# A change to a kernel

A Trainium2 kernel in Tile. Each change is traced through the code before it is run; then its result is given, and at the end why.

## The kernel

This version passes the check below. Parts that the changes do not touch are left out, as marked.

~~~python
from contextlib import ExitStack
import concourse.bass as bass
import concourse.tile as tile
from concourse import mybir
from concourse._compat import with_exitstack
F32 = mybir.dt.float32
BF = mybir.dt.bfloat16
I32 = mybir.dt.int32
AF = mybir.ActivationFunctionType
ALU = mybir.AluOpType
AX = mybir.AxisListType
PSUM = bass.MemoryType.PSUM
DRAM = bass.MemoryType.DRAM
HEADS = 8
DIM = 16
SCALE = 0.25
EPS = 1e-5
SLOPE = 0.1
FAR = 1e30
@with_exitstack
def general_path(ctx: ExitStack, tc: tile.TileContext, x, src, dst, edge_attr,
                              edge_weight, Wq, bq, Wk, bk, Wv, bv, Wo, bo, lam, out):
    nc = tc.nc
    N, F = x.shape
    E = src.shape[0]
    P = 128
    NH = -(-N // P)
    NREST = N - (NH - 1) * P
    NPART, NFIN = 14, 7
    assert F == P and NH % NPART == 0 and NH % NFIN == 0
    J = E // P
    EREST = E - J * P
    B = 4
# ... lines 34 to 38 left out
    R = 32
    LOG, ATT, DST = 24, 24, 25
    consts = ctx.enter_context(tc.tile_pool(name="consts", bufs=1))
    dram = ctx.enter_context(tc.tile_pool(name="dram", bufs=1, space=DRAM))
    q_table = dram.tile([NH * P, F], F32, name="q_table")
# ... lines 44 to 47 left out
    ident = consts.tile([P, P], F32, name="ident")
    nc.vector.tensor_scalar(ident, jp, 0.0, None, op0=ALU.is_equal)
# ... lines 50 to 52 left out
    nc.vector.tensor_scalar(ident_hi, ident, float(P), None, op0=ALU.mult)
    earlier = consts.tile([P, P], F32, name="earlier")
    nc.vector.tensor_scalar(earlier, jp, 0.0, None, op0=ALU.is_lt)
    later = consts.tile([P, P], F32, name="later")
    nc.vector.tensor_scalar(later, jp, 0.0, None, op0=ALU.is_gt)
    slots = consts.tile([P, P], BF, name="slots")
    nc.gpsimd.iota(slots, pattern=[[1, P]], base=0, channel_multiplier=0,
                   allow_small_or_imprecise_dtypes=True)
# ... lines 61 to 67 left out
    end = consts.tile([P, NH], F32, name="end")
# ... lines 69 to 72 left out
    for lo in range(0, NH, NPART):
# ... lines 74 to 77 left out
    wk = consts.tile([P, F], F32, name="wk")
# ... lines 79 to 87 left out
    with tc.tile_pool(name="wload", bufs=2) as wload, \
            tc.tile_pool(name="wps", bufs=2, space=PSUM) as wps:
# ... lines 90 to 95 left out
    edges = tc.alloc_tile_pool(name="edges", bufs=1)
# ... lines 97 to 101 left out
    att = edges.tile([P, J + 1], F32, name="att")
# ... lines 103 to 105 left out
    with tc.tile_pool(name="prep", bufs=1) as prep:
        nc.vector.memset(dst_i[:, J:], 0)
        per_edge(dst, dst_i)
        part = prep.tile([P, J + 1], I32, name="part")
# ... lines 110 to 112 left out
        part = prep.tile([P, J + 1], I32, name="part2")
        nc.vector.tensor_single_scalar(part, dst_i, 7, op=ALU.logical_shift_right)
# ... lines 115 to 135 left out
    with tc.tile_pool(name="node", bufs=2) as node, \
            tc.tile_pool(name="node_ps", bufs=2, space=PSUM) as node_ps, \
            tc.tile_pool(name="hist", bufs=4) as hist, \
            tc.tile_pool(name="hist_ps", bufs=1, space=PSUM) as hist_ps:
        for lo in range(0, NH, NPART):
# ... lines 141 to 176 left out
        before = hist.tile([P, 1], F32, name="before", bufs=1)
        nc.vector.tensor_copy(before, before_ps)
        nc.vector.tensor_scalar(end, upto, before, None, op0=ALU.add)
        nc.vector.tensor_sub(start, end, degree)
    def to_rows(pool, at, shape, name):
# ... lines 182 to 192 left out
    with tc.tile_pool(name="work", bufs=3) as work, \
            tc.tile_pool(name="tables", bufs=3) as tables, \
            tc.tile_pool(name="edge_ps", bufs=1, space=PSUM) as edge_ps:
        whole = edge_attr[:J * P, :].rearrange("(p j) f -> p j f", p=P)
        table = start
        for j, nb, p in groups:
            ea = work.tile([P, B, F], F32, name="ea", bufs=4)
# ... lines 200 to 203 left out
            qq = work.tile([P, B, 2, F], F32, name="qq", bufs=4)
            for b in range(nb):
                for i, idx in ((0, src_i), (1, dst_i)):
                    nc.gpsimd.indirect_dma_start(
                        out=qq[:p, b, i, :], out_offset=None, in_=q_table,
                        in_offset=bass.IndirectOffsetOnAxis(ap=idx[:p, j + b:j + b + 1], axis=0))
# ... lines 210 to 225 left out
            at = work.tile([P, 2, B], F32, name="at")
# ... lines 227 to 230 left out
                same = work.tile([P, P], F32, name="same", bufs=2)
# ... lines 232 to 243 left out
            eT_ps = edge_ps.tile([P, B, P], F32, name="eT_ps", bufs=2)
            for b in range(nb):
                nc.tensor.transpose(eT_ps[:, b, :p], ea[:p, b, :], ident[:p, :p])
            eT = work.tile([P, B, P], F32, name="eT", bufs=2)
            nc.scalar.copy(eT[:, :nb, :p], eT_ps[:, :nb, :p])
            k_ps = edge_ps.tile([P, B, F], F32, name="k_ps", bufs=2)
# ... lines 250 to 252 left out
            prod = work.tile([P, B, 3, F], F32, name="prod", bufs=2)
# ... lines 254 to 256 left out
            line = work.tile([P, B, R], F32, name="line")
# ... lines 258 to 270 left out
    W = 512
    NB = W // P
    lists = ordered.rearrange("(g s e c) r -> s e g (c r)", g=4, s=NS, e=P)
    kept = states.rearrange("(g s e c) r -> s e g c r", g=4, s=NS, e=P)
    with tc.tile_pool(name="scan", bufs=2) as scan, \
            tc.tile_pool(name="scan_ps", bufs=2, space=PSUM) as scan_ps, \
            tc.tile_pool(name="back_ps", bufs=2, space=PSUM) as back_ps:
        last_d, last_m, last_den, last_num = None, None, None, None
        for s in range(NS):
            ls = scan.tile([P, 4, C, R], F32, name="ls", bufs=3)
            nc.sync.dma_start(ls.rearrange("p g c r -> p g (c r)"), lists[s])
            for c0 in range(0, C, NB):
# ... lines 283 to 289 left out
                l_ps = scan_ps.tile([P, W], F32, name="l_ps")
# ... lines 291 to 308 left out
                far = scan.tile([P, W], F32, name="far")
# ... lines 310 to 338 left out
    with tc.tile_pool(name="ends", bufs=1) as ends, \
            tc.tile_pool(name="fin", bufs=2) as fin, \
            tc.tile_pool(name="fin_ps", bufs=2, space=PSUM) as fin_ps:
# ... lines 342 to 344 left out
        some = ends.tile([P, NH], F32, name="some")
        nc.vector.tensor_scalar(some, degree, 0.0, None, op0=ALU.is_gt)
# ... lines 347 to 355 left out
        rows = to_rows(ends, spot, [P, 4, NH], "rows")
        for lo in range(0, NH, NFIN):
            st = fin.tile([P, NFIN, 4, 3 * R], F32, name="st", bufs=3)
            for i in range(NFIN):
                for g in range(4):
                    nc.gpsimd.indirect_dma_start(
                        out=st[:, i, g, :], out_offset=None, in_=states,
                        in_offset=bass.IndirectOffsetOnAxis(ap=rows[:, g, lo + i:lo + i + 1], axis=0))
            part = slice(lo, lo + NFIN)
# ... lines 365 to 374 left out
            for g in range(4):
                w_g = fin.tile([P, NFIN, LOG], F32, name="w_g")
                nc.vector.tensor_sub(w_g, st[:, :, g, 0:LOG], top)
                nc.scalar.activation(w_g, w_g, AF.Exp, scale=SCALE)
                for i in range(2):
                    part_g = st[:, :, g, (i + 1) * R:(i + 1) * R + LOG]
# ... lines 381 to 391 left out
            nc.vector.tensor_mul(score, score,
                                 some[:, part, None].to_broadcast([P, NFIN, HEADS]))
            h = fin.tile([P, NFIN, F], F32, name="h")
            nc.vector.tensor_mul(h.rearrange("p n (h d) -> p (n h) d", d=DIM),
                                 v_sb[:, part, :].rearrange("p n (h d) -> p (n h) d", d=DIM),
                                 score.rearrange("p n h -> p (n h)")[:, :, None]
                                 .to_broadcast([P, NFIN * HEADS, DIM]))
            y = fin.tile([P, NFIN, F], F32, name="y")
            for i in range(0, NFIN, B):
                nb = min(B, NFIN - i)
                h_ps = fin_ps.tile([P, B, P], F32, name="h_ps")
                for b in range(nb):
                    nc.tensor.transpose(h_ps[:, b, :], h[:, i + b, :], ident)
                hT = fin.tile([P, B, P], F32, name="hT")
                nc.scalar.copy(hT[:, :nb], h_ps[:, :nb])
# ... lines 407 to 411 left out
                nc.scalar.copy(o[:, :nb], o_ps[:, :nb])
# ... lines 413 to 420 left out
def ordered_path(ctx: ExitStack, tc: tile.TileContext, flag, x, src, dst, edge_attr, edge_weight,
                 Wq, bq, Wk, bk, Wv, bv, Wo, bo, lam, out):
    nc = tc.nc
    N, F = x.shape
    E = src.shape[0]
    P = 128
    NI = -(-N // P)
    NP = P * NI
    BE, JN = 512, 4
    NB = -(-E // BE)
    S = 5
    T = (NB + S - 1) // S
    G = T - 1
    RB = 4
    RW = NB // RB
    RC = RB * BE
    EL = E - (NB - 1) * BE
    assert S * G + 1 == NB and NB % RB == 0 and EL % JN == 0
    W = 42
    K3 = 3 * W
    H3 = 3 * HEADS
    R = S * H3
    HEAD = 64
# ... lines 444 to 448 left out
    START, RATE, NEAR = round(G * BE * N / E), BE * N // E, 90
# ... lines 450 to 453 left out
    def stored_at(u):
        of = parts_of(u)
        t = -(-(UN * (u + 1) + NEAR - START * of[0]) // RATE)
        return t + 2 if len(of) == 1 and t < T else None
    dram = ctx.enter_context(tc.tile_pool(name="dram", bufs=1, space=DRAM))
    q_table = dram.tile([NP, F], F32, name="q_table")
    q3_table = dram.tile([3 * NP, F], BF, name="q3_table")
    rel_d = dram.tile([NB, BE], BF, name="rel_d")
    far_d = dram.tile([NB * BE + JN], BF, name="far_d")
    sums = [dram.tile([NP, 2, 2 * H3], F32, name=f"sums{i}") for i in range(S)]
    consts = ctx.enter_context(tc.tile_pool(name="consts", bufs=1))
    jp = consts.tile([P, P], I32, name="jp")
    nc.gpsimd.iota(jp, pattern=[[1, P]], base=0, channel_multiplier=-1)
    ident = consts.tile([P, P], F32, name="ident")
    nc.vector.tensor_scalar(ident, jp, 0.0, None, op0=ALU.is_equal)
# ... lines 469 to 473 left out
    nc.vector.tensor_reduce(third, threes, AX.X, ALU.add)
    before = consts.tile([P, 1], F32, name="before")
    nc.vector.tensor_scalar(before, third, -1.0, None, op0=ALU.mult)
    ones3 = consts.tile([3, P], BF, name="ones3")
    nc.vector.memset(ones3, 1.0)
    eps = consts.tile([P, 1], F32, name="eps")
    nc.vector.memset(eps, EPS)
    wq, wv, wk, wo = [consts.tile([P, F], F32, name=n) for n in ("wq", "wv", "wk", "wo")]
    b3 = consts.tile([3, 3, F], BF, name="b3")
    bv3, bk3, bo3 = [b3[:, i, None, :].to_broadcast([3, JN, F]) for i in range(3)]
# ... lines 484 to 486 left out
    blank = jp.bitcast(F32)[:, :2 * 2 * H3]
    nc.vector.memset(blank, 0.0)
    src_i = consts.tile([P, NB, JN], I32, name="src_i")
    att_t = consts.tile([P, NB, JN], F32, name="att_t")
    K4 = 1 + S * JN
    shows = consts.tile([K4, JN, S, W], BF, name="shows")
    ends_t = [consts.tile([K4, P], BF, name=f"ends_t{i}") for i in range(2)]
    for to in ends_t:
        nc.vector.memset(to[0:1, :], 1.0)
# ... lines 496 to 502 stand in the diff
    pinned = {}
    def pin(inst):
        engine = str(inst.ins.engine)
        if engine in pinned:
            tc.add_manual_dep(inst.ins, pinned[engine], mybir.DependencyInfo(
                mybir.DependencyClass.NoSync, mybir.DependencyReason.DATA), reason="in order")
        pinned[engine] = inst.ins.name
        return inst
    def rows_in(to, t, q):
        top, cut = (RW - 1) * RC, 96
        pin(q.dma_start(to[0:cut, :], t[:cut * RC].rearrange("(r c) -> r c", c=RC)))
        pin(q.dma_start(to[cut:RW - 1, :], t[cut * RC:top].rearrange("(r c) -> r c", c=RC)))
        pin(q.dma_start(to[RW - 1:RW, :E - top], t[None, top:E]))
    qqs, st, eas, behind, base_v = {}, {}, {}, {}, {}
    def block_rows(t):
        lo = t if t < G else t - 1
        return lo, slice(0, S * G) if t < G else slice(1, S * G + 1)
    def fetch(t):
# ... lines 521 to 560 stand in the diff
                    tc.add_manual_dep(rows.ins, behind[g - LOOK, j], mybir.DependencyInfo(
# ... lines 562 to 567 stand in the diff
        to = to.rearrange("p (u k) f -> p u (k f)", k=2)
        full = min(lo + n, NU - 1) - lo
        if full < n:
            nc.gpsimd.memset(to[96:, full:, :], 0.0)
            pin(q.dma_start(to[:LAST, full, :],
                            x[(NU - 1) * 2 * P:, :].rearrange("(p k) f -> p (k f)", k=2)))
        pin(q.dma_start(to[:, :full, :], units(x, lo, full, F)))
    with tc.tile_pool(name="prep", bufs=1) as prep, \
            tc.tile_pool(name="node", bufs=2) as node, \
            tc.tile_pool(name="prep_ps", bufs=2, space=PSUM) as prep_ps, \
            tc.tile_pool(name="node_ps", bufs=3, space=PSUM) as node_ps:
        lam_sb = prep.tile([RW, 1], F32, name="lam_sb")
        pin(nc.sync.dma_start(lam_sb, lam[None, :].to_broadcast([RW, 1])))
        w_in = prep.tile([P, 4, F], F32, name="w_in")
        pin(nc.sync.dma_start(w_in[:, 0, :], Wq))
        src_r = prep.tile([RW, RC], I32, name="src_r", tag="step")
# ... lines 584 to 586 left out
        dst_r = prep.tile([RW, RC + 2], I32, name="dst_r")
# ... lines 588 to 591 left out
        for lo, hi in zip(LOADS, LOADS[1:]):
            nodes_in(xq[:, 2 * lo:2 * hi, :], lo, hi - lo, nc.sync)
            if lo == 0:
                pin(nc.sync.dma_start(bq_all, bq[None, :].to_broadcast([P, F])))
        rows_in(src_r, src, nc.sync)
        rows_in(weight, edge_weight.rearrange("e o -> (e o)"), nc.sync)
        rows_in(dst_r[:, 1:RC + 1], dst, nc.sync)
        pin(nc.gpsimd.dma_start(dst_r[1:, 0:1], dst[RC - 1:(RW - 1) * RC:RC, None]))
        pin(nc.gpsimd.dma_start(dst_r[:RW - 1, RC + 1:], dst[RC:(RW - 1) * RC + 1:RC, None]))
        b_row = prep.tile([1, 3, F], F32, name="b_row")
        for i, b in enumerate((bv, bk, bo)):
            pin(nc.sync.dma_start(b_row[:, i, :], b[None, :]))
        due = prep.tile([1, T, S], F32, name="due")
        nc.gpsimd.iota(due, pattern=[[RATE, T], [START, S]], base=0, channel_multiplier=0,
# ... lines 606 to 609 left out
        for s in range(S):
            at = s * G * BE
            pin(nc.sync.dma_start(bases[:, :, s:s + 1], dst[None, at:at + G * BE + 1:BE, None]))
            n = min(T, (E - at - HEAD) // BE + 1)
            pin(nc.sync.dma_start(heads[:, :n, s:s + 1],
                                  dst[None, at + HEAD - 1:at + (n - 1) * BE + HEAD:BE, None]))
            n = min(T, (E - at) // BE)
            pin(nc.sync.dma_start(tops[:, :n, s:s + 1],
                                  dst[None, at + BE - 1:at + (n - 1) * BE + BE:BE, None]))
        pin(nc.sync.dma_start(tops[:, T - 1:, S - 1:S], dst[None, E - 1:E, None]))
        for i, w in enumerate((Wv, Wk, Wo)):
            pin(nc.gpsimd.dma_start(w_in[:, i + 1, :], w))
        lam_v = nc.values_load(lam_sb[0:1, 0:1].bitcast(I32))
        with tc.If(lam_v != 0x3F800000):
            nc.gpsimd.tensor_tensor(weight, weight, lam_sb.to_broadcast([RW, RC]), op=ALU.pow)
# ... lines 625 to 633 left out
        def turn_edges(of, to, which=range(RB)):
            cols = of.rearrange("r (a p j) -> r a j p", a=RB, j=JN)
            for a in which:
                t_ps = prep_ps.tile([P, JN, RW], F32, name="t_ps")
                for j in range(JN):
                    pin(nc.tensor.transpose(t_ps[:, j, :], cols[:, a, j, :], ident[:RW, :RW]))
# ... lines 640 to 644 left out
        def of_tile():
            return prep.tile([P, RC], BF, name="of", bufs=2)[:RW]
# ... lines 647 to 655 left out
        def edges_3():
            of = got["cuts"] = of_tile()
            pin(nc.gpsimd.tensor_scalar(of, got["step"][:, :RC], 0.0, -FAR, op0=ALU.is_gt, op1=ALU.mult))
            base_c = prep.tile([RW, RB], F32, name="base_c")
            pin(nc.vector.tensor_copy(base_c, dst_f[:, 1:RC + 1:BE]))
            for a in range(RB):
                part = rel[:, a * BE:(a + 1) * BE]
                pin(nc.vector.tensor_scalar(part, part, base_c[:, a:a + 1], 1.0, op0=ALU.subtract,
                                            op1=ALU.add))
# ... lines 665 to 667 left out
        def edges_4():
            pin(nc.sync.dma_start(far_d[:NB * BE].rearrange("(r c) -> r c", c=RC), got["cuts"]))
            pin(nc.sync.dma_start(far_d[None, NB * BE:], got["cuts"][0:1, 0:JN]))
            pin(nc.sync.dma_start(rel_d.rearrange("(r a) e -> r a e", a=RB), got["rel_b"]))
        def edges_5():
            bad = got["bad"] = prep.tile([RW, 1], F32, name="bad")
            pin(nc.vector.tensor_reduce(bad, got["step"][:, :RC], AX.X, ALU.min))
        def turn_w(i, to):
            w_ps = prep_ps.tile([P, F], F32, name="t_ps")
            pin(nc.tensor.transpose(w_ps, w_in[:, i, :], ident))
            pin(nc.scalar.copy(to, w_ps))
        def turn_ws():
            for i, to in ((1, wv), (2, wk), (3, wo)):
                turn_w(i, to)
        def biases():
            terms = prep.tile([1, 3, 3, F], BF, name="terms", tag="terms")
# ... lines 684 to 688 left out
            for i in range(3):
                pin(nc.sync.dma_start(b3[i:i + 1], terms[:, i]))
# ... lines 691 to 704 left out
        def scale(lo, hi, total, sq):
            of = inv[:, lo:hi]
            pin(nc.scalar.activation(of, sq, AF.Sqrt, bias=eps, scale=1.0 / F))
# ... lines 708 to 714 left out
        def rectify(g):
            for i in tiles_of(g):
                pin(nc.scalar.activation(xq[:, i, :], xq[:, i, :], AF.Relu, bias=shift[:, i:i + 1],
                                         scale=inv[:, i:i + 1]))
        def turn_h(g):
            n = len(tiles_of(g))
            h_ps = node_ps.tile([P, JN, P], F32, name="h_ps")
            for b, i in enumerate(tiles_of(g)):
                pin(nc.tensor.transpose(h_ps[:, b, :], xq[:, i, :], ident))
            hT = hTs[g] = node.tile([P, JN, P], F32, name="hT", bufs=2)
            pin(nc.scalar.copy(hT[:, :n], h_ps[:, :n]))
        def nodes_q(g):
# ... lines 727 to 732 left out
            pin(nc.vector.tensor_add(q, q_ps[:, :n], bq_all[:, None, :].to_broadcast([P, n, F])))
            pin(nc.sync.dma_start(units(q_table, g * 2, n // 2, F),
                                  q.rearrange("p (u k) f -> p u (k f)", k=2)))
            del hTs[g]
        q3s = {}
        def terms_q(g):
            if g < GN:
                n = len(tiles_of(g))
                q = xq[:, g * JN:g * JN + n, :]
                q3 = node.tile([P, JN, 3, F], BF, name="q3", bufs=4)
                q3 = q3s[g] = q3[:, :n]
                pin(nc.scalar.copy(q3[:, :, 0, :], q))
                pin(nc.vector.tensor_sub(q, q, q3[:, :, 0, :]))
            if g > 0:
# ... lines 747 to 749 left out
                pin(nc.scalar.copy(q3[:, :, 1, :], q))
# ... lines 751 to 757 left out
        parts = [(2 * lo, 2 * hi) for lo, hi in zip(LOADS, LOADS[1:])]
# ... lines 759 to 762 left out
        def ready(upto):
            while measured and measured[0][0] < (upto + 1) * JN:
                scale(*measured.pop(0))
        measure(1)
        ready(1)
        for g in range(-2, GN):
            if g + 2 < GN:
                rectify(g + 2)
            if 0 <= g + 1 < GN:
                turn_h(g + 1)
            if g >= 0:
                nodes_q(g)
            ready(g + 4)
# ... lines 776 to 785 stand in the diff
            if g == 3:
                fetch(0)
            if g == 2:
                edges_5()
        bad = got["bad"]
        found = prep.tile([1, 8], F32, name="found")
        bad_ps = prep_ps.tile([1, P], F32, name="t_ps")
        pin(nc.tensor.transpose(bad_ps[:, :RW], bad, ident[:RW, :RW]))
        nc.vector.tensor_reduce(found[:, 0:1], bad_ps[:, :RW], AX.X, ALU.min)
        nc.vector.tensor_scalar(found[:, 0:1], found[:, 0:1], 0.0, None, op0=ALU.is_lt)
        base_f = prep.tile([1, T, S], F32, name="base_f", tag="terms")
# ... lines 797 to 801 left out
        nc.vector.tensor_sub(head_f[:, 1:], head_f[:, 1:], top_f[:, :T - 1])
        nc.vector.tensor_reduce(found[:, 6:7], head_f[:, 1:].rearrange("o t s -> o (t s)"), AX.X, ALU.min)
        nc.vector.tensor_scalar(found[:, 6:7], found[:, 6:7], 0.5, None, op0=ALU.is_lt)
        nc.vector.tensor_sub(top_f, top_f, base_f)
        nc.vector.tensor_reduce(found[:, 1:2], top_f.rearrange("o t s -> o (t s)"), AX.X, ALU.max)
# ... lines 807 to 809 left out
        nc.vector.tensor_reduce(found[:, 2:3], halo[:, 1:S], AX.X, ALU.max)
        nc.vector.tensor_sub(halo[:, 0:S - 2], base_f[:, 1, 2:S], base_f[:, 0, 1:S - 1])
        nc.vector.tensor_scalar(halo[:, 0:S - 2], halo[:, 0:S - 2], float(W) - 0.5, None, op0=ALU.is_lt)
        nc.vector.tensor_reduce(found[:, 3:4], halo[:, 0:S - 2], AX.X, ALU.max)
        far = top_f
        nc.vector.tensor_sub(far, base_f, due)
        nc.vector.tensor_reduce(found[:, 4:5], far, AX.XY, ALU.min)
        nc.vector.tensor_scalar(found[:, 4:5], found[:, 4:5], -float(NEAR), None, op0=ALU.is_lt)
        nc.vector.tensor_reduce(found[:, 5:6], far[:, 0:2], AX.XY, ALU.max)
        nc.vector.tensor_scalar(found[:, 5:6], found[:, 5:6], float(NEAR), None, op0=ALU.is_gt)
        nc.vector.tensor_reduce(found[:, 7:8], found[:, 0:7], AX.X, ALU.max)
        nc.vector.tensor_copy(flag, found[:, 7:8])
    fin = ctx.enter_context(tc.tile_pool(name="fin", bufs=2))
# ... lines 823 to 830 left out
    class Nodes:
# ... lines 832 to 835 left out
        def load_x(self, to=None):
            self.x = fin.tile([P, JN, F], F32, name="x_in", bufs=5) if to is None else to
            for i, u in enumerate(self.of):
                unit_in(self.x[:, 2 * i:2 * i + 2, :], u)
        def load_sums(self, to=None, more=None):
            self.ab = fin.tile([P, JN, 2, 2 * H3], F32, name="ab", bufs=3) if to is None else to
            self.more = []
            for i, u in enumerate(self.of):
                both = slice(2 * i, 2 * i + 2)
                of = parts_of(u)
                def rows(s):
                    return (sums[s][u * UN:(u + 1) * UN].rearrange("(p k) i c -> p k (i c)", p=P))
                pin(nc.sync.dma_start(self.ab[:, both].rearrange("p k i c -> p k (i c)"), rows(of[0])))
                if len(of) > 1:
                    pin(nc.scalar.dma_start(more[:, both].rearrange("p k i c -> p k (i c)"), rows(of[1])))
                    self.more.append((self.ab[:, both], more[:, both]))
        def normalize(self, lo, hi):
            if lo == 0 and self.h is None:
                self.h = fin.tile([P, JN, F], F32, name="h", bufs=4)
            for b in range(lo, min(hi, self.n)):
                n = 2 * self.of[b // 2] + b % 2
                pin(nc.scalar.activation(self.h[:, b, :], self.x[:, b, :], AF.Relu,
                                         bias=shift[:, n:n + 1], scale=inv[:, n:n + 1]))
# ... lines 859 to 861 left out
        def scores(self):
            n = self.n
            pin(nc.vector.tensor_add(self.ab[:, :n, 0, :], self.ab[:, :n, 0, :], self.ab[:, :n, 1, :]))
            den, num = self.ab[:, :n, 0, 0:H3], self.ab[:, :n, 0, H3:]
# ... lines 866 to 871 left out
        def turn(self, to):
            for b in range(self.n):
                pin(nc.tensor.transpose(to[:, b, :], self.h[:, b, :], ident))
            if self.hT is None:
                self.hT = fin.tile([P, JN, P], F32, name="hT")
            pin(nc.scalar.copy(self.hT[:, :self.n], to[:, :self.n]))
        def product(self, to, bias, w):
            pin(nc.tensor.matmul(to[:, :self.n, :], ones3, bias[:, :self.n, :], start=True, stop=False))
# ... lines 880 to 882 left out
        def project_v(self, to):
            self.held = to
            self.product(to, bv3, wv)
        def weigh(self, to):
            pin(nc.vector.tensor_mul(
                self.h[:, :self.n, :].rearrange("p n (h d) -> p (n h) d", d=DIM),
                to[:, :self.n, :].rearrange("p n (h d) -> p (n h) d", d=DIM),
                self.score[:, :self.n, :].rearrange("p n h -> p (n h)")[:, :, None]
                .to_broadcast([P, self.n * HEADS, DIM])))
        def project_o(self, to):
# ... lines 893 to 895 left out
            self.held = to
            pin(nc.scalar.activation(o, to[:, :n], AF.Copy, scale=SLOPE))
        def add_x(self, engine):
            n, to = self.n, self.held
# ... lines 900 to 902 left out
        def store(self):
            for i, u in enumerate(self.of):
# ... lines 905 to 910 left out
    pairs, todo = {}, sorted((stored_at(u), u) for u in range(NU) if stored_at(u) is not None)
    for t in range(0, T - 1, 2):
        if len(todo) > 1 and todo[1][0] <= t:
            pairs[t] = Nodes([todo.pop(0)[1], todo.pop(0)[1]])
    rest = [u for _, u in todo] + [u for u in range(NU) if stored_at(u) is None]
    rest = [Nodes(rest[i:i + 2]) for i in range(0, len(rest), 2)]
# ... lines 917 to 924 stand in the diff
                d = st[g // S]["relb"][:, g % S, :]
                pin(nc.scalar.activation(d, d, AF.Abs, bias=before[:K3]))
                pin(nc.scalar.activation(oh, d, AF.Relu, bias=1.0, scale=-1.0))
# ... lines 928 to 980 stand in the diff
                head = st[t - 1]["head"] = scan.tile([R, HEAD], F32, name="head")
                pin(nc.vector.tensor_tensor_scan(head[:, ::-1], d["far"][:, HEAD:0:-1],
# ... lines 983 to 1010 stand in the diff
            pin(nc.sync.dma_start(ends[1:, :], rel_d[part].rearrange("(s b) (j p) -> s b j p", b=G, j=JN)
                                  [:, at, :, :]))
        def show_ends(t):
            sel = st[t]["sel"] = work.tile([P, JN, S, W], F32, name="sel")
            for i in range(0, JN, 2):
                d = small([P, 2, S, W], "d_ps")
                pin(nc.tensor.matmul(d.rearrange("p j s w -> p (j s w)"), ends_t[t % 2],
                                     shows[:, i:i + 2].rearrange("k j s w -> k (j s w)"),
                                     start=True, stop=True))
                pin(nc.scalar.activation(sel[:, i:i + 2], d, AF.Abs))
            pin(nc.scalar.activation(sel, sel, AF.Relu, bias=1.0, scale=-1.0))
# ... lines 1022 to 1033 stand in the diff
            d["rows"] = rows
        def put_rows(t):
            for i, (lo, own) in enumerate(trios):
                for k in own:
                    s = lo + k
                    first = 1 if t == 0 and s > 0 else 0
                    upto = 1 if t == T - 1 and s < S - 1 else W
                    pin(nc.sync.dma_start(
                        sums[s][first:NP][bass.ds(base_v[t][s], upto - first), t % 2, :],
                        st[t]["rows"][k * W + first:k * W + upto, i, k, :]))
            del st[t], base_v[t]
        def later(f, t):
            if 0 <= t < T:
                f(t)
        def nodes_before(t, s):
            new, old = pairs.get(t - t % 2), pairs.get(t - t % 2 - 2)
            if new and t % 2 == 1 and s == 4:
                new.project_v(small([P, JN, F], "node_ps"))
            if old and t % 2 == 0 and s == 4:
                old.project_o(small([P, JN, F], "node_ps"))
        def nodes_between(t, s):
# ... lines 1055 to 1065 left out
            if new and not even and s == 1:
                new.turn(small([P, JN, P], "node_ps"))
            if new and not even and s == 4:
                new.weigh(new.held)
            if old and even and s == (1 if t < T else 2):
                old.turn(small([P, JN, P], "node_ps"))
            if old and even and s == 4:
# ... lines 1073 to 1088 stand in the diff
                    of.load_x(to)
                if at == begin + 2:
                    of.normalize(0, 4)
                if at == (begin + 3 if r < 4 else LOOK + 3):
# ... lines 1093 to 1099 stand in the diff
        fetch(1)
        fetch_rows(1)
        one_hots(0)
        turn(0)
        spread_q(0)
        project(0)
# ... lines 1106 to 1117 stand in the diff
                project(g + 1)
                behind[g + 1, 1] = pinned[products]
            if g + 2 < end:
                turn(g + 2)
                behind[g + 1, 2] = pinned[products]
# ... lines 1123 to 1145 stand in the diff
            if g < S:
                of = [u for u in range(NU) if g in parts_of(u)]
                pin(nc.scalar.dma_start(
                    sums[g][of[0] * UN:(of[0] + len(of)) * UN].rearrange(
                        "(n p) i c -> p n (i c)", p=P),
                    blank[:, None, :].to_broadcast([P, 2 * len(of), 2 * 2 * H3])))
        ends_ab = [scan.tile([P, len(rest), JN, 2, 2 * H3], F32, name=f"ends_ab{i}", bufs=1) for i in range(2)]
        for r, of in enumerate(rest):
            of.load_sums(*[to[:, r] for to in ends_ab])
        for of in rest:
            of.add_sums()
        for r in range(len(rest) + 2):
            if r < len(rest):
                rest[r].scores()
                rest[r].weigh(rest[r].held)
            if 0 <= r - 1 < len(rest):
                rest[r - 1].turn(small([P, JN, P], "node_ps"))
            if 0 <= r - 2:
                rest[r - 2].project_o(small([P, JN, F], "node_ps"))
# ... lines 1165 to 1167 left out
def kernel_body(ctx: ExitStack, tc: tile.TileContext, x, src, dst, edge_attr,
                              edge_weight, Wq, bq, Wk, bk, Wv, bv, Wo, bo, lam, out):
    nc = tc.nc
    given = (x, src, dst, edge_attr, edge_weight, Wq, bq, Wk, bk, Wv, bv, Wo, bo, lam, out)
    flags = ctx.enter_context(tc.tile_pool(name="flags", bufs=1))
    flag = flags.tile([1, 1], I32, name="flag")
# ... lines 1174 to 1177 left out
_INS = ['x', 'src', 'dst', 'edge_attr_128', 'edge_weight1', 'L0_gnn_Wq', 'L0_gnn_bq', 'L0_gnn_Wk',
        'L0_gnn_bk', 'L0_gnn_Wv', 'L0_gnn_bv', 'L0_gnn_Wo', 'L0_gnn_bo', 'L0_gnn_lam']
_OUTS = [((12500, 128), 'float32')]
def kernel(**inputs):
# ... lines 1182 to 1192 left out
    for i, (shape, dtype) in enumerate(_OUTS):
# ... lines 1194 to 1200 left out
~~~

## The check

Each version is built for the chip and then run in the instruction-level simulator with its race detector on. The run must end, and the outputs must be finite and agree with the reference within bounds. A version can fail by a data race, a semaphore race, a deadlock, NaN or inf, wrong values, a read of memory that it has not written, or a refusal by the build. The simulator fills memory that was never written with NaN and refuses most reads of bytes that still belong to an earlier tile. Tile gives a tile its slot at its first write; tiles of one tag take their slots in the order in which the code first writes them, while other ready work may be reordered; a deadlock over slots is found when the kernel is built. The race detector takes semaphore waits and drains, with what follows from them, as order. Queue order serves between TensorE's matmuls and transposes, except in the row-tile case below; on another engine it does not order a compute instruction's write after an earlier compute instruction's read, whatever the distance. It also counts as data races, when nothing orders them, two engines on one PSUM bank and 32-partition quadrant, reads included; two matmuls from different row tiles of one tiling mode into one bank and quadrant; and two Pool instructions in which different Q7 cores both read or both write the same 16 partitions, the cores being counted from each operand's start partition. A wait on an engine's compute instruction covers its earlier compute instructions. Most reads of SBUF or PSUM bytes last written under another tensor's name are refused, padding included.

## Change 1, to the kernel above

~~~diff
--- before.py
+++ after.py
@@ -496,7 +496,8 @@
     bases = consts.tile([1, T, S], I32, name="bases")
     tops = consts.tile([1, T, S], I32, name="tops")
     heads = consts.tile([1, T, S], I32, name="heads")
-    LOOK, QQ, AHEAD, EA = 9, 11, 6, 7
+    LOOK, QQ = 13, 16
+    end = S * G
     edges = ctx.enter_context(ExitStack())
     gath = edges.enter_context(tc.tile_pool(name="gath", bufs=QQ))
     load = edges.enter_context(tc.tile_pool(name="load", bufs=2))
@@ -521,40 +522,37 @@
         if t >= T:
             return
         at, part = block_rows(t)
-        relb = load.tile([K3, S, BE], BF, name="relb")
-        pin(nc.sync.dma_start(relb, rel_d[part].rearrange("(s b) e -> s b e", b=G)
-                              [None, :, at, :].to_broadcast([K3, S, BE])))
+        relb = None
+        if t < G:
+            relb = load.tile([K3, S, BE], BF, name="relb")
+            pin(nc.sync.dma_start(relb, rel_d[part].rearrange("(s b) e -> s b e", b=G)
+                                  [None, :, at, :].to_broadcast([K3, S, BE])))
         far = load.tile([R, BE + 1], BF, name="far", bufs=4)
-        for s in range(S):
-            lo = (s * G + t) * BE
-            pin(nc.sync.dma_start(far[s * H3:(s + 1) * H3, :],
-                                  far_d[None, lo:lo + BE + 1].to_broadcast([H3, BE + 1])))
+        lo = t * BE
+        of = bass.AP(far_d.tensor, far_d.offset + lo, [[G * BE, S], [0, H3], [1, BE + 1]])
+        pin(nc.sync.dma_start(far, of))
         _, base_v[t] = nc.values_load_multi_w_load_instructions(
             bases[0:1, t, 0:S], engines=[mybir.EngineType.SP], min_val=0, max_val=N - 1,
             skip_runtime_bounds_check_because="the indices of nodes are below N")
         st[t] = dict(relb=relb, far=far)
     def fetch_rows(t):
-        if t >= T:
+        if t >= G:
             return
         win = st[t]["win"] = load.tile([K3, S, F], BF, name="win")
         for s in range(S):
             pin(nc.sync.dma_start(win[:, s, :], q3_table[bass.ds(base_v[t][s] * 3, K3), :]))
-    def fetch_edges(g):
-        if g < S * T:
-            ea = load.tile([P, JN * F], F32, name="ea", bufs=EA)
-            b0 = (g % S * G + g // S) * BE
-            n = min(BE, E - b0)
-            if n < BE:
-                nc.vector.memset(ea, 0.0)
-            pin(nc.sync.dma_start(ea[:n // JN, :],
-                                  edge_attr[b0:b0 + n, :].rearrange("(p j) f -> p (j f)", j=JN)))
-            eas[g] = ea
+    def fetch_edges(t):
+        if t < G:
+            ea = eas[t] = load.tile([P, S, JN * F], F32, name="ea")
+            pin(nc.sync.dma_start(
+                ea, edge_attr[:end * BE, :].rearrange("(s b p j) f -> p s b (j f)", s=S, b=G, p=P)
+                [:, :, t, :]))
     def gather(g):
-        if g < S * T:
-            qq = gath.tile([P, JN, 2, F], F32, name="qq")
+        if g < end:
+            qq = gath.tile([P, JN, F], F32, name="qq")
             for j in range(JN):
                 rows = pin(nc.gpsimd.indirect_dma_start(
-                    out=qq[:, j, 0, :], out_offset=None, in_=q_table,
+                    out=qq[:, j, :], out_offset=None, in_=q_table,
                     in_offset=bass.IndirectOffsetOnAxis(
                         ap=src_i[:, g % S * G + g // S, j:j + 1], axis=0)))
                 if (g - LOOK, j) in behind:
@@ -562,6 +560,19 @@
                         mybir.DependencyClass.Sync, mybir.DependencyReason.SCHED_ONLY),
                         reason="close behind the products")
             qqs[g] = qq
+    few = {}
+    def fetch_few():
+        few["i"] = consts.tile([EL, 2], I32, name="few_i")
+        few["ea"] = consts.tile([EL, F], F32, name="few_ea")
+        for i, t in enumerate((src, dst)):
+            pin(nc.sync.dma_start(few["i"][:, i:i + 1], t[end * BE:, None]))
+        pin(nc.sync.dma_start(few["ea"], edge_attr[end * BE:, :]))
+    def gather_few():
+        few["q"] = consts.tile([EL, 2, F], F32, name="few_q")
+        for i in range(2):
+            pin(nc.gpsimd.indirect_dma_start(
+                out=few["q"][:, i, :], out_offset=None, in_=q_table,
+                in_offset=bass.IndirectOffsetOnAxis(ap=few["i"][:, i:i + 1], axis=0)))
     def units(t, lo, n, c):
         return t[lo * 2 * P:(lo + n) * 2 * P, :].rearrange("(u p k) c -> p u (k c)", p=P, k=2)
     def nodes_in(to, lo, n, q):
@@ -776,10 +787,12 @@
             measure(g + 6 + min(max(g, 0), 6))
             if g in side:
                 side[g]()
-            if 9 <= g < 9 + AHEAD:
-                fetch_edges(g - 9)
+            if g == 9:
+                fetch_edges(0)
+                fetch_few()
         for g in range(LOOK):
             gather(g)
+        gather_few()
         edges_4()
         for g in range(GN + 1):
             terms_q(g)
@@ -917,8 +930,7 @@
     with tc.tile_pool(name="work", bufs=2) as work, \
             tc.tile_pool(name="scan", bufs=2) as scan, \
             tc.tile_pool(name="ps", bufs=1, space=PSUM) as ps:
-        ks, eTs, qds, ohs, lTs = {}, {}, {}, {}, {}
-        end = S * T
+        kqs, eTs, qds, ohs, lTs = {}, {}, {}, {}, {}
         def one_hots(g):
             if g < end:
                 oh = ohs[g] = work.tile([K3, BE], BF, name="oh", bufs=5)
@@ -928,53 +940,80 @@
         def turn(g):
             eT_ps = ps.tile([P, JN, P], F32, name="eT_ps", bufs=1)
             for j in range(JN):
-                pin(nc.tensor.transpose(eT_ps[:, j, :], eas[g][:, j * F:(j + 1) * F], ident))
+                pin(nc.tensor.transpose(eT_ps[:, j, :], eas[g // S][:, g % S, j * F:(j + 1) * F], ident))
             eT = work.tile([P, JN, P], F32, name="eT", bufs=3)
             pin(nc.scalar.copy(eT, eT_ps))
             eTs[g] = eT
-            del eas[g]
         def project(g):
-            k_ps = ps.tile([P, JN, F], F32, name="k_ps", bufs=2)
+            k_ps = kqs[g][:, 0]
             pin(nc.tensor.matmul(k_ps, ones3, bk3, start=True, stop=False))
             for j in range(JN):
                 pin(nc.tensor.matmul(k_ps[:, j, :], eTs[g][:, j, :], wk, start=False,
                                      stop=(j == JN - 1)))
-            ks[g] = k_ps
             del eTs[g]
         def spread_q(g):
             s, d = g % S, st[g // S]
-            qd_ps = ps.tile([P, JN, F], F32, name="qd_ps", bufs=2)
+            kqs[g] = ps.tile([P, 2, JN, F], F32, name="kq_ps", bufs=2)
+            qd_ps = kqs[g][:, 1]
             for j in range(JN):
                 pin(nc.tensor.matmul(qd_ps[:, j, :], ohs[g][:, j * P:(j + 1) * P],
                                      d["win"][:, s, :], start=(j == 0), stop=(j == JN - 1)))
-            pin(nc.scalar.copy(qqs[g][:, :, 1, :], qd_ps))
-            qds[g] = qd_ps
+            qds[g] = work.tile([P, JN, F], F32, name="qd")
+            pin(nc.scalar.copy(qds[g], qd_ps))
             del ohs[g]
         def logits(g):
             s, t = g % S, g // S
             if s == 0:
                 lTs[t] = scan.tile([P, JN, S, H3], F32, name="lT", bufs=4)
             prod = work.tile([P, JN, 3, F], F32, name="prod")
-            pin(nc.vector.tensor_mul(prod[:, :, 2, :], qqs[g][:, :, 0, :], qds[g]))
-            pin(nc.vector.tensor_mul(prod[:, :, 0:2, :], qqs[g],
-                                     ks[g][:, :, None, :].to_broadcast([P, JN, 2, F])))
+            pin(nc.vector.tensor_mul(prod[:, :, 0:2, :],
+                                     qqs[g][:, :, None, :].to_broadcast([P, JN, 2, F]),
+                                     kqs[g].rearrange("p i j f -> p j i f")))
+            pin(nc.vector.tensor_mul(prod[:, :, 2, :], qds[g], kqs[g][:, 0]))
             pin(nc.vector.tensor_reduce(lTs[t][:, :, s, :],
                                         prod.rearrange("p j i (h d) -> p j (i h) d", d=DIM), AX.X,
                                         ALU.add))
-            del ks[g], qds[g], qqs[g]
+            del kqs[g], qds[g], qqs[g]
         last = {}
         def small(shape, name):
             return ps.tile(shape, F32, name=name, tag="small", bufs=3)
+        l_end = scan.tile([R, HEAD], F32, name="l_end", bufs=1)
         def turn_logits(t):
             l_ps = small([R, P, JN], "l_ps")
             for j in range(JN):
                 pin(nc.tensor.transpose(l_ps[:, :, j], lTs[t][:, j].rearrange("p s c -> p (s c)"),
                                         ident))
-            st[t]["l"] = l_ps
+            st[t]["l"] = l_ps.rearrange("r p j -> r (p j)")
+            if t == 0:
+                l_few = scan.tile([R, HEAD], F32, name="l_few", bufs=1)
+                pin(nc.scalar.copy(l_few, st[t]["l"][:, :HEAD]))
+                pin(nc.sync.dma_start(l_end[:R - H3, :], l_few[H3:, :]))
+        def logits_few():
+            nc.vector.memset(l_end, 0.0)
+            eT_ps = small([P, EL], "few_ps")
+            pin(nc.tensor.transpose(eT_ps, few["ea"], ident[:EL, :EL]))
+            eT = scan.tile([P, EL], F32, name="few_eT", bufs=1)
+            pin(nc.scalar.copy(eT, eT_ps))
+            k_ps = small([EL, F], "few_ps")
+            pin(nc.tensor.matmul(k_ps, ones3[:, :EL], b3[:, 1, :], start=True, stop=False))
+            pin(nc.tensor.matmul(k_ps, eT, wk, start=False, stop=True))
+            prod = scan.tile([EL, 3, F], F32, name="few_prod", bufs=1)
+            pin(nc.vector.tensor_mul(prod[:, 0:2, :], few["q"],
+                                     k_ps[:, None, :].to_broadcast([EL, 2, F])))
+            pin(nc.vector.tensor_mul(prod[:, 2, :], few["q"][:, 0, :], few["q"][:, 1, :]))
+            l = scan.tile([EL, H3], F32, name="few_l", bufs=1)
+            pin(nc.vector.tensor_reduce(l, prod.rearrange("p i (h d) -> p (i h) d", d=DIM), AX.X,
+                                        ALU.add))
+            l_ps = small([H3, EL], "few_ps")
+            pin(nc.tensor.transpose(l_ps, l, ident[:EL, :EL]))
+            lT = scan.tile([H3, EL], F32, name="few_lT", bufs=1)
+            pin(nc.scalar.copy(lT, l_ps))
+            pin(nc.sync.dma_start(l_end[R - H3:, :EL], lT))
         def scan_on(t):
             d = st[t]
+            n = BE if t < G else HEAD
             u = d["u"] = scan.tile([R, BE], F32, name="u", bufs=3)
-            pin(nc.vector.tensor_tensor_scan(u, d["far"][:, :BE], d["l"].rearrange("r p j -> r (p j)"),
+            pin(nc.vector.tensor_tensor_scan(u[:, :n], d["far"][:, :n], d["l"] if t < G else l_end,
                                              last.get("u", -FAR), op0=ALU.add, op1=ALU.max))
             last["u"] = u[:, BE - 1:]
             if t > 0:
@@ -983,28 +1022,39 @@
                                                  u[:, HEAD - 1::-1], -FAR, op0=ALU.add, op1=ALU.max))
         def scan_back(t):
             d = st[t]
-            m = d["m"] = scan.tile([R, BE], F32, name="m")
-            pin(nc.vector.tensor_tensor_scan(m[:, ::-1], d["far"][:, BE:0:-1], d["u"][:, ::-1],
-                                             d["head"][:, 0:1] if t < T - 1 else -FAR,
-                                             op0=ALU.add, op1=ALU.max))
+            if t < G:
+                m = d["m"] = scan.tile([R, BE], F32, name="m")
+                pin(nc.vector.tensor_tensor_scan(m[:, ::-1], d["far"][:, BE:0:-1], d["u"][:, ::-1],
+                                                 d["head"][:, 0:1], op0=ALU.add, op1=ALU.max))
+            else:
+                head = st[t - 1]["head"]
+                m = d["m"] = scan.tile([R, HEAD], F32, name="m_end", bufs=1)
+                pin(nc.vector.tensor_sub(m, head, l_end))
         def turn_max(t):
             d = st[t]
+            n, width = (P, BE) if t < G else (HEAD // JN, HEAD)
             m_ps = d["mT"] = small([P, JN, R], "m_ps")
             for j in range(JN):
-                pin(nc.tensor.transpose(m_ps[:, j, :], d["m"][:, j:BE:JN], ident[:R, :R]))
+                pin(nc.tensor.transpose(m_ps[:n, j, :], d["m"][:, j:width:JN], ident[:R, :R]))
         def powers(t):
             d = st[t]
             back = d["back"] = work.tile([P, JN, S, 2, H3], F32, name="back")
-            e = back[:, :, :, 0, :]
-            pin(nc.vector.tensor_sub(e, lTs[t], d["mT"].rearrange("p j (s c) -> p j s c", s=S)))
-            pin(nc.scalar.activation(e, e, AF.Exp, scale=SCALE))
-            del lTs[t]
+            mT = d["mT"].rearrange("p j (s c) -> p j s c", s=S)
+            if t < G:
+                e = back[:, :, :, 0, :]
+                pin(nc.vector.tensor_sub(e, lTs[t], mT))
+                pin(nc.scalar.activation(e, e, AF.Exp, scale=SCALE))
+                del lTs[t]
+            else:
+                n = HEAD // JN
+                pin(nc.scalar.activation(back[:n, :, :, 0, :], mT[:n], AF.Exp, scale=-SCALE))
         def weigh_powers(t):
             at, part = block_rows(t)
             att = att_t[:, part, :].rearrange("p (s b) j -> p j s b", b=G)[:, :, :, at:at + 1]
             back = st[t]["back"]
-            pin(nc.vector.tensor_mul(back[:, :, :, 1, :], back[:, :, :, 0, :],
-                                     att.to_broadcast([P, JN, S, H3])))
+            n = P if t < G else HEAD // JN
+            pin(nc.vector.tensor_mul(back[:n, :, :, 1, :], back[:n, :, :, 0, :],
+                                     att[:n].to_broadcast([n, JN, S, H3])))
         def select(t):
             at, part = block_rows(t)
             ends = ends_t[t % 2]
@@ -1022,12 +1072,13 @@
         trios = [(0, (0, 1, 2)), (S - 3, (1, 2))]
         def to_rows(t):
             d = st[t]
+            n = P if t < G else HEAD // JN
             w_ps = small([3 * W, 2, 3, 2 * H3], "w_ps")
             for i, (lo, _) in enumerate(trios):
                 for j in range(JN):
                     pin(nc.tensor.matmul(w_ps[:, i].rearrange("p s c -> p (s c)"),
-                                         d["sel"][:, j, lo:lo + 3, :].rearrange("p s w -> p (s w)"),
-                                         d["back"][:, j, lo:lo + 3].rearrange("p s i c -> p (s i c)"),
+                                         d["sel"][:n, j, lo:lo + 3, :].rearrange("p s w -> p (s w)"),
+                                         d["back"][:n, j, lo:lo + 3].rearrange("p s i c -> p (s i c)"),
                                          start=(i == 0 and j == 0), stop=(i == 1 and j == JN - 1)))
             rows = work.tile([3 * W, 2, 3, 2 * H3], F32, name="rows")
             pin(nc.scalar.copy(rows, w_ps))
@@ -1073,16 +1124,14 @@
                 old.add_x(nc.vector)
             if old and not even and s == 0:
                 old.store()
-        starts, holds = (0, 1, 3, 4, 6), ("eT_ps", "k_ps", "k_ps", "qd_ps", "qd_ps")
+        starts = (0, 1, 3, 4, 6)
         assert len(rest) <= len(starts)
         late, turned = {}, {2: (0, 1), 5: (2, 3), 7: (4,)}
-        def spare():
-            return gath.tile([P, JN, 2, F], F32, name="qq").rearrange("p j i f -> p (j i f)")
-        def halves():
-            return spare().rearrange("p (i j f) -> i p j f", i=2, j=JN)
+        def halves(n=2):
+            return [gath.tile([P, JN, F], F32, name="qq") for _ in range(n)]
         def begin_rest(at):
             if at in turned:
-                late.update(zip(turned[at], halves()))
+                late.update(zip(turned[at], halves(len(turned[at]))))
             for r, (of, begin) in enumerate(zip(rest, starts)):
                 if at == begin:
                     to, of.h = halves()
@@ -1093,7 +1142,13 @@
                     of.hT = late[r]
                     of.turn(small([P, JN, P], "node_ps"))
                 if at == LOOK + (3, 4, 7, 7, 7)[r]:
-                    of.held = ps.tile([P, JN, F], F32, name=holds[r], bufs=1 if r == 0 else 2)
+                    if r == 0:
+                        of.held = ps.tile([P, JN, F], F32, name="eT_ps", bufs=1)
+                    elif r in (1, 3):
+                        late["kq"] = ps.tile([P, 2, JN, F], F32, name="kq_ps", bufs=2)
+                        of.held = late["kq"][:, 0]
+                    else:
+                        of.held = late["kq"][:, 1]
                     of.product(of.held, bv3, wv)
         products = str(mybir.EngineType.PE)
         fetch_rows(0)
@@ -1106,12 +1161,13 @@
         turn(1)
         one_hots(1)
         one_hots(2)
-        for g in range(end + 2 * S):
+        for g in range(end + 2 * S + 1):
             s, t = g % S, g // S
             nodes_before(t, s)
             if g < end:
                 gather(g + LOOK)
-                fetch_edges(g + AHEAD)
+                if s == 0:
+                    fetch_edges(t + 1)
             if g + 1 < end:
                 spread_q(g + 1)
                 behind[g + 1, 0] = pinned[products]
@@ -1123,23 +1179,34 @@
             if g < end:
                 logits(g)
             one_hots(g + 3)
+            now = [t - 2] if t < G else [G - 2, G - 1, G] if t == G else []
             if s == 0:
-                later(turn_logits, t - 1)
-                later(scan_on, t - 1)
-                later(select, t - 2)
+                if 0 < t <= G:
+                    turn_logits(t - 1)
+                    scan_on(t - 1)
+                if t == G:
+                    scan_on(G)
+                for i in now:
+                    later(select, i)
             elif s == 1:
-                later(scan_back, t - 2)
+                for i in now:
+                    later(scan_back, i)
+                if t == 1:
+                    logits_few()
             elif s == 2:
-                later(turn_max, t - 2)
-                later(powers, t - 2)
+                for i in now:
+                    later(turn_max, i)
+                    later(powers, i)
             elif s == 3:
-                later(show_ends, t - 2)
-                later(weigh_powers, t - 2)
+                for i in now:
+                    later(show_ends, i)
+                    later(weigh_powers, i)
                 fetch(t + 2)
                 fetch_rows(t + 2)
             else:
-                later(to_rows, t - 2)
-                later(put_rows, t - 2)
+                for i in now:
+                    later(to_rows, i)
+                    later(put_rows, i)
             behind[g + 1, 3] = pinned[products]
             nodes_between(t, s)
             begin_rest(g - (end - LOOK))
~~~

### Trace

1. The hunks in order.
 - Constants: `LOOK, QQ = 13, 16`; `end = S * G`.
 - `fetch`: `relb` only for t < G; one DMA for `far` from a hand-built `bass.AP`.
 - `fetch_edges`: one `ea` of [P, S, JN*F] per step, two slots.
 - `gather`: `qq` becomes [P, JN, F].
 - New `fetch_few` and `gather_few`, with tiles in `consts`.
 - Prep loop: calls adjusted.
 - `turn`, `project`, `spread_q`, `logits`: two-bank `kq_ps`, a new `qd`, and a new order in `prod`.
 - `turn_logits`, `logits_few`, `l_end`: logits of the closing blocks.
 - `scan_on`, `scan_back`, `turn_max`, `powers`, `weigh_powers`, `to_rows`: short forms at t == G.
 - `begin_rest`: `halves` and `held` remapped.
 - Main loop: `now` holds three steps at t == G.

2. Constants. RW must lie above 96 (`cut`) and at most 128, NB must be a multiple of 4, and NB must equal 5G + 1. With N = 12500, E = 212500 would fit: NB = 416, G = 83, T = 84, EL = 20. E is not printed, so these numbers are illustrative. What follows needs only T = G + 1.

3. PSUM. `kq_ps` is [P, 2, 4, 128] fp32, 4 KiB, two banks; two slots take four banks. `eT_ps` takes one and `small` takes three, eight in all. The old count was 2 + 2 + 1 + 3 = 8. K lies in one bank of the tile and qd in the other, so their `start` flags do not clear each other; the Trainium skill's page on PSUM limits the clearing to the 2 KiB bank. This closes.

4. `kqs[g]` is made in `spread_q(g)` and used in `project(g)`. The preamble calls `spread_q(0)` before `project(0)`, and the loop calls `spread_q(g + 1)` before `project(g + 1)`. Tile g+1 needs the slot of g-1, whose last reader `logits(g - 1)` ran one trip earlier. This closes. The first multiply in `logits` has one PSUM input and one SBUF input, and so has the second (`qds` is now SBUF), as VectorE requires.

5. `gath` holds tiles g to g+13, 14 of 16 slots. The tiles of `halves` come after the last gather and follow slots whose `logits` has run or will run without needing them. No cycle shows there. For `ea`, step t+1 is written at s == 0 of step t into the slot of t-1. The last `turn` of step t-1 is issued at g = 5t-3, so that closes too.

6. Does `far` match its source? The destination is [120, 513] and the source has dims 5, 24 and 513, with equal element counts. Whether the builder accepts different dim lists is not printed, so nothing rests on it. Its last element is at (4G + G)*512 + 512 = (NB-1)*512 + 512, inside NB*512 + 4.

7. `l_end`. At t = 1, s = 0, `turn_logits(0)` issues `dma_start(l_end[:R - H3, :], l_few[H3:, :])`. At t = 1, s = 1, `logits_few` starts with `nc.vector.memset(l_end, 0.0)` over all 120 rows. Tile orders the second write after the first, so rows 0 to 95 become zero and the boundary logits of streams 0 to 3 are lost. This is a wrong-value fault touching about four nodes.

8. `logits` now writes index 1 as q·qd and index 2 as qd·k. `logits_few` writes index 1 as qd·k (from `few["q"]` times `k_ps`) and index 2 as q·qd. A node that spans the last full block and the tail mixes the two kinds. This is also a value fault, on at most one node.

9. The main loop at t == G. `now = [G - 2, G - 1, G]`, so each stage runs for three steps before the next stage starts. At s == 2 `powers` runs for G-2, G-1 and G; `weigh_powers` and `show_ends` run at s == 3, and `to_rows` at s == 4. Each `powers` makes `work.tile([P, JN, S, 2, H3], F32, name="back")`. The pool is `tc.tile_pool(name="work", bufs=2)` and the tile gives no `bufs` of its own. So two slots must hold three tiles.

10. When is the slot of back(G-2) or back(G-1) released? Before t == G, back(G-3) is finished by `to_rows(G - 3)` at t = G-1, s = 4, so back(G-2) and back(G-1) take the two slots. The first write of back(G) is `nc.scalar.activation(back[:n, :, :, 0, :], ...)` at t = G, s = 2. It needs back(G-2) released. The last readers of back(G-2) are the matmuls of `to_rows(G - 2)` at s = 4, with `d["back"][:n, j, lo:lo + 3]` as operand.

11. Could the scheduler run `to_rows(G - 2)` first, since other ready work may be reordered? Those matmuls also read `d["sel"]`, written by `show_ends(G - 2)` through `pin(nc.scalar.activation(sel, sel, AF.Relu, ...))`. That activation is pinned on ScalarE. `pin` adds an edge from each pinned instruction to the previous pinned one of its engine, and the activation of `powers(G)` was pinned earlier on ScalarE. The cycle is therefore: exp of `powers(G)` waits for the slot of back(G-2); the slot waits for `to_rows(G - 2)`; that waits for sel(G-2); sel(G-2) waits on ScalarE behind exp of `powers(G)`. Back(G-1) gives no way out, since its readers come later still.

12. `sel` has the same shape of fault: three `work` tiles from `show_ends` at s == 3 with two slots, all read at s == 4. The third first write, a pinned activation, waits for `to_rows(G - 2)`. Its matmuls are pinned on TensorE behind the matmuls of `show_ends(G)`. Those take two of the three slots of `small`, freed by the blocked activation and one behind it, so this may close a second cycle.

13. Of the other tiles at t == G, `u` has three slots for three steps; `head` has two for st[G-2] and st[G-1]; `m` has two plus `m_end`; `lT` has four. These hold. `ends_t[t % 2]` does not: `select(G)` writes the buffer of `select(G - 2)` before `show_ends(G - 2)` reads it, a value fault on a whole step.

14. Ranking. Steps 7, 8 and 13 give wrong values, but only in a kernel that builds. The slot cycle of steps 9 to 11 does not depend on data or timing: three live `back` tiles, two slots, and a pinned ScalarE order that forbids the release. It is met when the kernel is built. The forecast is a deadlock over the slots of `back`.

Verdict before the run: it deadlocks (chance of passing: 3 in 100).

### Result

The version deadlocked.

~~~text
DeadlockException: Deadlock detected!
Tile qq_23712 (needed by I-23834, InstTensorCopy from kernel.py::890) is waiting for a slot of tag 'qq' (without tag= or offset=, a tile's tag is its name) of pool 'gath' (bufs=16); all of that tag's slots are held by qq_23198, qq_23267, qq_23322, qq_23380, qq_23465, qq_23466, qq_23527, qq_23528, qq_23573, qq_23574, qq_23628, qq_23629, qq_23673, qq_23674, qq_23711, qq_23775.
If the tiles on a line above must be live at the same time, raise bufs= for their tag or give some of them another tag.
  line 1263, in kernel: with _tile.TileContext(nc) as tc:
~~~

## Trying a fix

Step 5 missed this. The waiting `qq_23712` is likely `hT` of `rest[3]`: pinned ScalarE copy `I-23834` in `Nodes.turn`, trip at = 7. That copy needs a seventeenth slot: x and h of `rest[0]` to `rest[3]` (8), `hT` of 0 to 3 (4), x of `rest[4]` (1), and the gathers end-4 to end-1 (4). `logits(end - 4)` frees the next slot, but its `qd` copy is pinned behind the waiting copy. At = 8 also asks for 17. `LOOK, QQ = 13, 16` with single-tile `halves` set it off, `starts` being unchanged. Later starts need no more memory. The same slip stands in `back` and `sel` (steps 9 to 12), cured by finishing step G after the other two. That order, an earlier memset and the old `prod` order mend steps 13, 7 and 8.

~~~diff
--- before.py
+++ after.py
@@ -967,8 +967,8 @@
                 lTs[t] = scan.tile([P, JN, S, H3], F32, name="lT", bufs=4)
             prod = work.tile([P, JN, 3, F], F32, name="prod")
-            pin(nc.vector.tensor_mul(prod[:, :, 0:2, :],
+            pin(nc.vector.tensor_mul(prod[:, :, 0:3:2, :],
                                      qqs[g][:, :, None, :].to_broadcast([P, JN, 2, F]),
                                      kqs[g].rearrange("p i j f -> p j i f")))
-            pin(nc.vector.tensor_mul(prod[:, :, 2, :], qds[g], kqs[g][:, 0]))
+            pin(nc.vector.tensor_mul(prod[:, :, 1, :], qds[g], kqs[g][:, 0]))
             pin(nc.vector.tensor_reduce(lTs[t][:, :, s, :],
                                         prod.rearrange("p j i (h d) -> p j (i h) d", d=DIM), AX.X,
@@ -979,4 +979,5 @@
             return ps.tile(shape, F32, name=name, tag="small", bufs=3)
         l_end = scan.tile([R, HEAD], F32, name="l_end", bufs=1)
+        nc.vector.memset(l_end, 0.0)
         def turn_logits(t):
             l_ps = small([R, P, JN], "l_ps")
@@ -990,5 +991,4 @@
                 pin(nc.sync.dma_start(l_end[:R - H3, :], l_few[H3:, :]))
         def logits_few():
-            nc.vector.memset(l_end, 0.0)
             eT_ps = small([P, EL], "few_ps")
             pin(nc.tensor.transpose(eT_ps, few["ea"], ident[:EL, :EL]))
@@ -1125,5 +1125,5 @@
             if old and not even and s == 0:
                 old.store()
-        starts = (0, 1, 3, 4, 6)
+        starts = (0, 1, 3, 5, 8)
         assert len(rest) <= len(starts)
         late, turned = {}, {2: (0, 1), 5: (2, 3), 7: (4,)}
@@ -1187,5 +1187,5 @@
                 if t == G:
                     scan_on(G)
-                for i in now:
+                for i in now[:2]:
                     later(select, i)
             elif s == 1:
@@ -1195,9 +1195,9 @@
                     logits_few()
             elif s == 2:
-                for i in now:
+                for i in now[:2]:
                     later(turn_max, i)
                     later(powers, i)
             elif s == 3:
-                for i in now:
+                for i in now[:2]:
                     later(show_ends, i)
                     later(weigh_powers, i)
@@ -1205,7 +1205,10 @@
                 fetch_rows(t + 2)
             else:
-                for i in now:
+                for i in now[:2]:
                     later(to_rows, i)
                     later(put_rows, i)
+                for i in now[2:]:
+                    for f in (select, turn_max, powers, show_ends, weigh_powers, to_rows, put_rows):
+                        later(f, i)
             behind[g + 1, 3] = pinned[products]
             nodes_between(t, s)
~~~

With starts 0, 1, 3, 5 and 8 the pinned order needs at most 16 `qq` slots, reached at at = 8 as 13 rest tiles plus 3 gathers; at 10 it is 14 plus 1. Step G now takes its `back`, `sel` and `ends_t` after `to_rows(G - 2)`. No tile is added. The count is exact with no slack at one trip, and the hand-built `far` source and the SBUF total remain unproved, so a hidden second fault is possible. Chance of passing: 66 in 100.

The patched version passed the check.

The pass confirms that the later starts close the `qq` cycle, and that memory and the `far` source are accepted; the patched version was not run on a chip. It cures the fault and adds no slot, giving up the earlier starts of `rest[3]` and `rest[4]` and part of the three-step batch. The hunks for steps 7, 8 and 9 to 13 were not tested alone. No further printed place needs mending.

## Why change 1 failed

Tile gives a slot at a tile's first write, in code order. So the live tiles of a tag must fit at each such write, counting as freed only those whose last reader does not wait for that write, directly or through other instructions. Here `logits(end - 4)` is not itself pinned on ScalarE, but the `qd` copy that it reads is pinned behind the waiting copy. In the original kernel one `spare()` slot served two halves: at `at` = 7, where g = end - 2, 7 spares have been written and at most one gather remains, at most 8 of 11.

On a chip. The build stops while the instructions are being ordered, so no program exists and nothing reaches a chip.

The trace in hindsight. The outcome was forecast, but by a wrong cause. Step 5 is false in "No cycle shows there" and in the sentence before it: the slot that `hT` of `rest[3]` needs follows a `logits` that cannot run until that `hT` is written. Step 14 is false in "a deadlock over the slots of `back`": the message names `qq`, and the blocked write belongs to g = end - 6, before t == G. Steps 9 to 12 recount a cycle that no run reached, step 12 partly as a guess; the patched version finishes step G after the other two, which also removes the `ends_t` clash of step 13. Steps 7 and 8 name real slips in order and index, but no run shown tells whether either exceeds the check's bounds. Step 6's doubt is settled: the patched version keeps that `far` DMA and passes.

To carry over. When a change draws more slots from a shared pool, looks further ahead with them, or alters how many it has, count the live tiles at every first write, the tail of the loop included, taking as freed only those whose release does not wait, directly or through other instructions, for the instruction that needs the slot.
